# Graph message passing, then causal attention over product-key memory lookups

A Trainium2 kernel in raw Bass, and a series of changes to it. Each change is traced through the code, then its result is given.

For each of 16 batches the kernel normalizes `x`, passes messages through `adj` and forms `x2`; for each of 8 heads it then ranks product keys, gathers 16 table rows per token, combines them into keys and values, and adds causal attention projected by `wo` to `acc`, the last head writing its sum into `fin`. Each engine runs its own program, and on the tensor, scalar and vector engines `schedule` lays out the same nest: an outer loop over batches, an inner loop over pairs of heads, and a peeled last batch. A `step` attends with one head while the next head's `front`, `rank` and `choose` run, and the gpsimd queue gathers rows into `got`. Of eight PSUM tensors of one bank each, seven carry the tensor engine's results and `const_ps` holds a copy of the identity, and counting semaphores order every hand-over between engines. On the vector engine the semaphore `chain` orders dependent instructions, with thresholds counted while the code is traced and reset by `restart()`.

## The inputs

The reference program's inputs, by name, type and shape:

~~~text
x: float32 [16, 512, 128]
adj: int32 [16, 512, 512]
L0_gnn_W_msg: float32 [128, 128]
L0_gnn_W_upd: float32 [128, 128]
L0_gnn_bias: float32 [128]
L0_ffn_Wq_pk: float32 [128, 1024]
L0_ffn_pk_keys: float32 [2, 128, 8, 64]
L0_ffn_Wq: float32 [128, 1024]
L0_ffn_keys_table: float32 [131072, 128]
L0_ffn_values_table: float32 [131072, 128]
L0_ffn_Wo: float32 [1024, 128]
~~~

## The kernel

This version passes the check below.

~~~python
from concourse import bass, mybir
from concourse.alu_op_type import AluOpType as ALU
F32 = mybir.dt.float32
U32 = mybir.dt.uint32
I32 = mybir.dt.int32
ACT = mybir.ActivationFunctionType
AX = mybir.AxisListType
P = 128
B, N, D = 16, 512, 128
T = N // P
H = 8
SIDES, NKEYS, DKEY = 2, 128, 64
TOPK = 16
ROWS = NKEYS * NKEYS
STEPS = B * H
RUN = [TOPK // (i + 1) for i in range(TOPK)]
START = [sum(RUN[:i]) for i in range(TOPK)]
NCAND = sum(RUN)
GROUPS = []
for _i in range(TOPK):
    if GROUPS and RUN[GROUPS[-1][0]] == RUN[_i]:
        GROUPS[-1][1] += 1
    else:
        GROUPS.append([_i, 1])
LOWEST = -3.4e38
EPS = 1e-5
SCALE = float(D) ** -0.5
def program(nc, x, adj, w_msg, w_upd, bias, wqpk_t, keys_t, wq, table, wo, out):
    def sb(name, shape, dt=F32):
        return nc.alloc_sbuf_tensor(name, shape, dt)
    def pb(name):
        return nc.alloc_psum_tensor(name, [P, 512], F32)
    sem = nc.alloc_semaphore
    w_hu = sb("w_hu", [P, 2 * D])
    bias_all = sb("bias_all", [P, D])
    wqpk_sb = sb("wqpk_sb", [DKEY, SIDES * H * D])
    keys_sb = sb("keys_sb", [DKEY, SIDES * H * NKEYS])
    w_sim = sb("w_sim", [P, H * SIDES * NKEYS])
    wq_sb = sb("wq_sb", [P, H * D])
    wq_head = sb("wq_head", [P, D])
    wo_sb = sb("wo_sb", [P, H, D])
    ident = sb("ident", [P, P])
    mask = sb("mask", [P, N])
    iota_i = sb("iota_i", [P, NCAND], I32)
    iota_f = sb("iota_f", [P, NCAND])
    head_row = sb("head_row", [P, H])
    x_in = sb("x_in", [P, T, D])
    adj_i = sb("adj_i", [P, T, N], I32)
    adj_f = sb("adj_f", [P, T, N])
    stats = sb("stats", [P, T, 6])
    meanvar = sb("meanvar", [P, T, 2])
    var = sb("var", [P, T])
    sd = sb("sd", [P, T])
    rstd = sb("rstd", [P, T])
    rstd2 = sb("rstd2", [P, T])
    xn = sb("xn", [P, T, D])
    xnT = sb("xnT", [P, N])
    hu = sb("hu", [P, T, 2 * D + 1])
    deg = sb("deg", [P, T])
    degpos = sb("degpos", [P, T])
    upd = sb("upd", [P, T, D])
    x2 = sb("x2", [P, T, D])
    x2nT = sb("x2nT", [P, N])
    sim = sb("sim", [P, T, SIDES * NKEYS])
    sim_rest = sb("sim_rest", [P, 2 * SIDES, NKEYS])
    top_v = sb("top_v", [P, T, SIDES, TOPK])
    top_i = sb("top_i", [P, T, SIDES, TOPK], U32)
    top_f = sb("top_f", [P, T, SIDES, TOPK])
    cand = sb("cand", [P, T, NCAND])
    cand_rest = sb("cand_rest", [P, T, NCAND])
    cand_row = sb("cand_row", [P, T, NCAND])
    best = sb("best", [P, T, TOPK])
    place = sb("place", [P, T, TOPK], U32)
    onehot = sb("onehot", [P, T, TOPK, NCAND])
    gap = sb("gap", [P, T, TOPK])
    wexp = sb("wexp", [P, T, TOPK])
    wsum = sb("wsum", [P, T])
    rows = [sb(f"rows{i}", [P, T * TOPK], U32) for i in range(2)]
    wts = [sb(f"wts{i}", [P, T, TOPK]) for i in range(2)]
    qT = [sb(f"qT{i}", [P, N]) for i in range(2)]
    got = [sb(f"got{t}", [P, TOPK, 2 * D]) for t in range(T)]
    diag = [sb(f"diag{i}", [P, TOPK, P]) for i in range(2)]
    kv = sb("kv", [P, T, 2 * D])
    keyT = sb("keyT", [P, N])
    neg = sb("neg", [P, N])
    neg_max = sb("neg_max", [P, 1])
    prob = sb("prob", [P, N])
    prob_sum = sb("prob_sum", [P, 1])
    prob_inv = sb("prob_inv", [P, 1])
    probT = sb("probT", [P, N])
    headT = sb("headT", [P, P])
    acc = sb("acc", [P, T, D])
    fin = sb("fin", [P, T, D])
    front_ps = [pb("front_ps0"), pb("front_ps1")]
    comb_ps = [pb("comb_ps0"), pb("comb_ps1")]
    score_ps = pb("score_ps")
    probT_ps = pb("probT_ps")
    small_ps = pb("small_ps")
    const_ps = pb("const_ps")
    keyT_ps, headT_ps = (small_ps[:, i * P:(i + 1) * P] for i in range(2))
    proj_ps = probT_ps[:, 0:D]
    ident_ps = const_ps[:, 0:P]
    wts_loaded = sem("wts_loaded")
    x_loaded, adj_loaded, out_stored = sem("x_loaded"), sem("adj_loaded"), sem("out_stored")
    zeroed, consts = sem("zeroed"), sem("consts")
    setup_ps, setup_sb, setup_v = sem("setup_ps"), sem("setup_sb"), sem("setup_v")
    x_used, adj_cast = sem("x_used"), sem("adj_cast")
    var_ready, sd_ready = sem("var_ready"), sem("sd_ready")
    xn_ready, xnT_ready, xnT_copied = sem("xn_ready"), sem("xnT_ready"), sem("xnT_copied")
    hu_ready, hu_copied, msg_ready = sem("hu_ready"), sem("hu_copied"), sem("msg_ready")
    wq_ready, q_ready, q_copied = sem("wq_ready"), sem("q_ready"), sem("q_copied")
    sim_ready, sim_copied, sim_used = sem("sim_ready"), sem("sim_copied"), sem("sim_used")
    gap_ready, wexp_ready, rows_ready = sem("gap_ready"), sem("wexp_ready"), sem("rows_ready")
    gathered = [sem(f"gathered{t}") for t in range(T)]
    diag_ready, combined, kv_copied = sem("diag_ready"), sem("combined"), sem("kv_copied")
    keyT_ready, keyT_copied = sem("keyT_ready"), sem("keyT_copied")
    scored, neg_ready, prob_ready = sem("scored"), sem("neg_ready"), sem("prob_ready")
    probT_ready, probT_copied = sem("probT_ready"), sem("probT_copied")
    headT_ready, headT_copied = sem("headT_ready"), sem("headT_copied")
    projected, added = sem("projected"), sem("added")
    fin_ready, fin_free = sem("fin_ready"), sem("fin_free")
    chain = sem("chain")
    held = sem("held")
    def schedule(eng, setup, gnn, front, step):
        setup()
        gnn(0)
        front(0, 0, 0)
        with eng.Fori(0, B - 1) as b:
            with eng.Fori(0, H // 2 - 1) as i:
                step(b, i * 2, 0)
                step(b, i * 2 + 1, 1)
            step(b, H - 2, 0, gnn_too=True)
            step(b, H - 1, 1, last_head=True)
        with eng.Fori(0, H // 2 - 1) as i:
            step(B - 1, i * 2, 0)
            step(B - 1, i * 2 + 1, 1)
        step(B - 1, H - 2, 0)
        step(B - 1, H - 1, 1, last_head=True, last=True)
    block_ctx = nc.Block()
    block = block_ctx.__enter__()
    @block.sync
    def _(sp):
        def load_x(b):
            sp.dma_start(x_in[:, :, :], x[b].rearrange("(t p) d -> p t d", p=P)).then_inc(x_loaded, 16)
        def load_adj(b):
            sp.dma_start(adj_i[:, :, :], adj[b].rearrange("(t p) j -> p t j", p=P)).then_inc(adj_loaded, 16)
        def store(b):
            sp.dma_start(out[b].rearrange("(t p) d -> p t d", p=P), fin[:, :, :]).then_inc(out_stored, 16)
        load_x(0)
        load_adj(0)
        sp.dma_start(w_hu[:, 0:D], w_msg).then_inc(wts_loaded, 16)
        sp.dma_start(w_hu[:, D:2 * D], w_upd).then_inc(wts_loaded, 16)
        sp.dma_start(bias_all[:, :], bias.partition_broadcast(P)).then_inc(wts_loaded, 16)
        sp.dma_start(wqpk_sb[:, :], wqpk_t).then_inc(wts_loaded, 16)
        sp.dma_start(keys_sb[:, :], keys_t).then_inc(wts_loaded, 16)
        sp.dma_start(wq_sb[:, :], wq).then_inc(wts_loaded, 16)
        sp.dma_start(wo_sb[:, :, :], wo.rearrange("(h d) n -> d h n", d=D)).then_inc(wts_loaded, 16)
        sp.sem_inc(fin_free, 1)
        with sp.Fori(0, B - 1) as b:
            sp.wait_ge(x_used, b + 1)
            load_x(b + 1)
            sp.wait_ge(adj_cast, b + 1)
            load_adj(b + 1)
            sp.wait_ge(fin_ready, (b + 1) * T)
            store(b)
            sp.wait_ge(out_stored, (b + 1) * 16)
            sp.sem_inc(fin_free, 1)
        sp.wait_ge(fin_ready, B * T)
        store(B - 1)
        sp.wait_ge(out_stored, B * 16)
    @block.gpsimd
    def _(pool):
        pool.memset(ident[:, :], 0.0).then_inc(zeroed, 1)
        pool.memset(mask[:, :], 0.0).then_inc(zeroed, 1)
        pool.iota(iota_i[:, :], pattern=[[1, NCAND]], base=0, channel_multiplier=0).then_inc(consts, 1)
        pool.wait_ge(zeroed, 2)
        pool.affine_select(out=ident[:, :], in_=ident[:, :], compare_op=ALU.not_equal, fill=1.0, base=0,
                           pattern=[[-1, P]], channel_multiplier=1).then_inc(consts, 1)
        pool.affine_select(out=mask[:, :], in_=mask[:, :], compare_op=ALU.is_ge, fill=LOWEST, base=N - P,
                           pattern=[[-1, N]], channel_multiplier=1).then_inc(consts, 1)
        def step(s, par, first=False):
            pool.wait_ge(rows_ready, s + 1)
            pool.sem_inc(held, 1)
            for t in range(T):
                if not first:
                    pool.wait_ge(combined, s * T + (t + 1 - T))
                    pool.sem_inc(held, 1)
                for k in range(TOPK):
                    pool.indirect_dma_start(
                        out=got[t][:, k, :], out_offset=None, in_=table,
                        in_offset=bass.IndirectOffsetOnAxis(ap=rows[par][:, t * TOPK + k:t * TOPK + k + 1], axis=0),
                    ).then_inc(gathered[t], 16)
        step(0, 0, first=True)
        with pool.Fori(0, (STEPS - 2) // 2) as i:
            step(i * 2 + 1, 1)
            step(i * 2 + 2, 0)
        step(STEPS - 1, 1)
    @block.tensor
    def _(pe):
        def setup():
            pe.wait_ge(wts_loaded, 7 * 16)
            pe.wait_ge(consts, 3)
            for g in range(SIDES * H // 4):
                if g >= 2:
                    pe.wait_ge(setup_sb, g - 1)
                for j in range(4):
                    c = (g * 4 + j) * P
                    last = pe.matmul(front_ps[g % 2][:, j * P:(j + 1) * P], wqpk_sb[:, c:c + P],
                                     keys_sb[:, c:c + P], start=True, stop=True)
                last.then_inc(setup_ps, 1)
            pe.wait_ge(setup_sb, SIDES * H // 4)
            pe.wait_ge(setup_v, 1)
        def transpose_xn(n):
            pe.wait_ge(xn_ready, n + 1)
            for t in range(T):
                last = pe.transpose(front_ps[0][:, t * P:(t + 1) * P], xn[:, t, :], ident[:, :])
            last.then_inc(xnT_ready, 1)
        def gnn(b):
            if not isinstance(b, int):
                pe.wait_ge(q_copied, b * H)
                pe.wait_ge(sim_copied, b * H * 2)
            transpose_xn(b * 2)
            for i in range(2):
                if i == 0:
                    pe.wait_ge(xnT_copied, b * 2 + 1)
                for t in (2 * i, 2 * i + 1):
                    last = pe.matmul(front_ps[1 - i][:, (t % 2) * 2 * D:(t % 2 + 1) * 2 * D],
                                     xnT[:, t * P:(t + 1) * P], w_hu[:, :], start=True, stop=True)
                last.then_inc(hu_ready, 1)
            pe.wait_ge(adj_cast, b + 1)
            for i in range(2):
                pe.wait_ge(hu_copied, b * 2 + 2)
                for t in (2 * i, 2 * i + 1):
                    for j in range(T):
                        last = pe.matmul(front_ps[1 - i][:, (t % 2) * 2 * D:(t % 2) * 2 * D + D + 1],
                                         adj_f[:, j, t * P:(t + 1) * P], hu[:, j, 0:D + 1],
                                         start=(j == 0), stop=(j == T - 1))
                last.then_inc(msg_ready, 1)
            transpose_xn(b * 2 + 1)
        def front(b, h, par, first_head=False):
            f = b * H + h
            if first_head:
                pe.wait_ge(xnT_copied, b * 2 + 2)
            for i in range(2):
                if i == 0:
                    pe.wait_ge(q_copied, f)
                else:
                    pe.wait_ge(sim_copied, f * 2)
                for t in (2 * i, 2 * i + 1):
                    last = pe.matmul(front_ps[i][:, (t % 2) * 256:(t % 2 + 1) * 256], x2nT[:, t * P:(t + 1) * P],
                                     w_sim[:, bass.ds(h * 256, 256)], start=True, stop=True)
                last.then_inc(sim_ready, 1)
            pe.wait_ge(wq_ready, f + 1)
            pe.wait_ge(sim_copied, f * 2 + 1)
            pe.matmul(front_ps[0][:, :], wq_head[:, :], x2nT[:, :], start=True, stop=True).then_inc(q_ready, 1)
        def step(b, h, par, gnn_too=False, last_head=False, last=False):
            s = b * H + h
            if last_head and not last:
                front(b + 1, 0, 1 - par, first_head=True)
            elif not last:
                front(b, h + 1, 1 - par)
            def combine(t, k0, k1):
                if k0 == 0:
                    pe.wait_ge(gathered[t], s * (TOPK * 16) + TOPK * 16)
                    pe.wait_ge(diag_ready, s * T + t + 1)
                for k in range(k0, k1):
                    last = pe.matmul(comb_ps[t % 2][:, 0:2 * D], diag[t % 2][:, k, :], got[t][:, k, :],
                                     start=(k == 0), stop=(k == TOPK - 1))
                if k1 == TOPK:
                    last.then_inc(combined, 1)
            def key_transpose(t):
                pe.wait_ge(kv_copied, s * T + t + 1)
                pe.transpose(keyT_ps, kv[:, t, 0:D], ident[:, :]).then_inc(keyT_ready, 1)
            def scores(t):
                if t == 0:
                    pe.wait_ge(q_copied, s + 1)
                pe.wait_ge(keyT_copied, s * T + t + 1)
                pe.matmul(score_ps[:, 0:(t + 1) * P], qT[par][:, t * P:(t + 1) * P], keyT[:, 0:(t + 1) * P],
                          start=True, stop=True).then_inc(scored, 1)
            def prob_transpose(t):
                pe.wait_ge(prob_ready, s * T + t + 1)
                if t:
                    pe.wait_ge(added, s * T + t)
                for j in range(t + 1):
                    last = pe.transpose(probT_ps[:, j * P:(j + 1) * P], prob[:, j * P:(j + 1) * P], ident[:, :])
                last.then_inc(probT_ready, 1)
            def values(t):
                pe.wait_ge(probT_copied, s * T + t + 1)
                for j in range(t + 1):
                    last = pe.matmul(headT_ps, kv[:, j, D:2 * D], probT[:, j * P:(j + 1) * P],
                                     start=(j == 0), stop=(j == t))
                last.then_inc(headT_ready, 1)
            def project(t):
                pe.wait_ge(headT_copied, s * T + t + 1)
                pe.matmul(proj_ps, headT[:, :], wo_sb[:, bass.ds(h, 1), :].rearrange("p a n -> p (a n)"),
                          start=True, stop=True).then_inc(projected, 1)
            stages = (key_transpose, scores, prob_transpose, values, project)
            cuts = (0, 3, 5, 10, 13, TOPK)
            combine(0, 0, TOPK)
            for t in range(1, T):
                for stage, k0, k1 in zip(stages, cuts, cuts[1:]):
                    combine(t, k0, k1)
                    stage(t - 1)
                if t == 2 and gnn_too:
                    gnn(b + 1)
            for stage in stages:
                stage(T - 1)
        def first_front(b, h, par):
            front(b, h, par, first_head=True)
        schedule(pe, setup, gnn, first_front, step)
    @block.scalar
    def _(act):
        def copy(dst, src, scale=1.0):
            return act.activation(dst, src, ACT.Copy, scale=scale)
        def setup():
            for g in range(SIDES * H // 4):
                act.wait_ge(setup_ps, g + 1)
                copy(w_sim[:, g * 512:(g + 1) * 512], front_ps[g % 2][:, :]).then_inc(setup_sb, 1)
        def root(n):
            act.wait_ge(var_ready, n + 1)
            act.activation(sd[:, :], var[:, :], ACT.Sqrt).then_inc(sd_ready, 1)
        def gnn(b):
            act.wait_ge(adj_loaded, b * 16 + 16)
            copy(adj_f[:, :, :], adj_i[:, :, :]).then_inc(adj_cast, 1)
            root(b * 2)
            act.wait_ge(xnT_ready, b * 2 + 1)
            copy(xnT[:, :], front_ps[0][:, :]).then_inc(xnT_copied, 1)
            for i in range(2):
                act.wait_ge(hu_ready, b * 2 + i + 1)
                ps = front_ps[1 - i][:, :].rearrange("p (t c) -> p t c", t=2)
                copy(hu[:, 2 * i:2 * i + 2, 0:D], ps[:, :, 0:D])
                copy(hu[:, 2 * i:2 * i + 2, D + 1:], ps[:, :, D:2 * D]).then_inc(hu_copied, 1)
            root(b * 2 + 1)
            act.wait_ge(xnT_ready, b * 2 + 2)
            copy(x2nT[:, :], front_ps[0][:, :]).then_inc(xnT_copied, 1)
        def front(b, h, par, first=False):
            f = b * H + h
            act.wait_ge(q_ready, f)
            act.sem_inc(held, 1)
            copy(wq_head[:, :], wq_sb[:, bass.ds(h * D, D)]).then_inc(wq_ready, 1)
            for i in range(2):
                act.wait_ge(sim_ready, f * 2 + i + 1)
                if not first:
                    act.wait_ge(sim_used, f * 2 + (i - 1))
                copy(sim[:, 2 * i:2 * i + 2, :], front_ps[i][:, :]).then_inc(sim_copied, 1)
            act.wait_ge(q_ready, f + 1)
            copy(qT[par][:, :], front_ps[0][:, :], scale=SCALE).then_inc(q_copied, 1)
        def weights(f):
            act.wait_ge(gap_ready, f + 1)
            act.activation(wexp[:, :, :], gap[:, :, :], ACT.Exp).then_inc(wexp_ready, 1)
        def first_front(b, h, par):
            front(b, h, par, first=True)
            weights(b * H + h)
        def step(b, h, par, gnn_too=False, last_head=False, last=False):
            s = b * H + h
            if last_head and not last:
                front(b + 1, 0, 1 - par)
            elif not last:
                front(b, h + 1, 1 - par)
            def take_kv(t):
                act.wait_ge(combined, s * T + t + 1)
                copy(kv[:, t, :], comb_ps[t % 2][:, 0:2 * D]).then_inc(kv_copied, 1)
            def take_keyT(t):
                act.wait_ge(keyT_ready, s * T + t + 1)
                copy(keyT[:, t * P:(t + 1) * P], keyT_ps).then_inc(keyT_copied, 1)
            def exponent(t):
                act.wait_ge(neg_ready, s * T + t + 1)
                act.activation(prob[:, 0:(t + 1) * P], neg[:, 0:(t + 1) * P], ACT.Exp, bias=neg_max[:, :],
                               scale=-1.0, accum_out=prob_sum[:, :]).then_inc(prob_ready, 1)
            def take_probT(t):
                act.wait_ge(probT_ready, s * T + t + 1)
                copy(probT[:, 0:(t + 1) * P], probT_ps[:, 0:(t + 1) * P]).then_inc(probT_copied, 1)
            def take_headT(t):
                act.wait_ge(headT_ready, s * T + t + 1)
                copy(headT[:, :], headT_ps).then_inc(headT_copied, 1)
            def attend(t):
                take_keyT(t)
                exponent(t)
                take_probT(t)
                take_headT(t)
            for t in range(T):
                if t:
                    attend(t - 1)
                take_kv(t)
                if t == 1 and not last:
                    weights(s + 1)
                if t == 2 and gnn_too:
                    gnn(b + 1)
            attend(T - 1)
        schedule(act, setup, gnn, first_front, step)
    @block.vector
    def _(dve):
        count = [0]
        def link(instruction):
            instruction.then_inc(chain, 1)
            count[0] += 1
            return count[0]
        def after(n):
            dve.wait_ge(chain, n)
        def restart():
            after(count[0])
            dve.sem_clear(chain)
            count[0] = 0
        def setup():
            dve.wait_ge(consts, 3)
            dve.tensor_copy(ident_ps, ident[:, :])
            dve.tensor_copy(iota_f[:, :], iota_i[:, :])
            for h in range(H):
                dve.memset(head_row[:, h:h + 1], float(h * ROWS))
            n = link(dve.memset(hu[:, :, D:D + 1], 1.0))
            after(n)
            dve.sem_inc(setup_v, 1)
            restart()
        def layernorm(src, n):
            for t in range(T):
                a = link(dve.bn_stats(stats[:, t, :], src[:, t, :]))
            for t in range(T):
                after(a - T + 1 + t)
                c = link(dve.bn_aggr(meanvar[:, t, :], stats[:, t, :]))
            after(c)
            dve.tensor_scalar(var[:, :], meanvar[:, :, 1], EPS, None, ALU.add).then_inc(var_ready, 1)
            dve.wait_ge(sd_ready, n + 1)
            after(link(dve.reciprocal(rstd[:, :], sd[:, :])))
            after(link(dve.tensor_tensor(rstd2[:, :], rstd[:, :], rstd[:, :], ALU.mult)))
            after(link(dve.tensor_tensor(rstd2[:, :], rstd2[:, :], var[:, :], ALU.mult)))
            after(link(dve.tensor_scalar(rstd2[:, :], rstd2[:, :], -0.5, 1.5, ALU.mult, ALU.add)))
            after(link(dve.tensor_tensor(rstd[:, :], rstd[:, :], rstd2[:, :], ALU.mult)))
            for t in range(T):
                a = link(dve.tensor_scalar(xn[:, t, :], src[:, t, :], meanvar[:, t, 0:1], rstd[:, t:t + 1],
                                           ALU.subtract, ALU.mult))
            after(a)
            dve.sem_inc(xn_ready, 1)
        def gnn(b):
            restart()
            dve.wait_ge(x_loaded, b * 16 + 16)
            dve.sem_inc(held, 1)
            layernorm(x_in, b * 2)
            for i in range(2):
                dve.wait_ge(msg_ready, b * 2 + i + 1)
                ps = front_ps[1 - i][:, :].rearrange("p (t c) -> p t c", t=2)
                d, g = deg[:, 2 * i:2 * i + 2], degpos[:, 2 * i:2 * i + 2]
                a = link(dve.tensor_scalar(d, ps[:, :, D], 1.0, None, ALU.max))
                c = link(dve.tensor_scalar(g, ps[:, :, D], 0.0, None, ALU.is_gt))
                after(a)
                after(link(dve.reciprocal(d, d)))
                after(link(dve.tensor_tensor(d, d, g, ALU.mult)))
                for t in (2 * i, 2 * i + 1):
                    a = link(dve.scalar_tensor_tensor(upd[:, t, :], ps[:, t % 2, 0:D], deg[:, t:t + 1],
                                                      hu[:, t, D + 1:], ALU.mult, ALU.add))
            after(a)
            after(link(dve.tensor_tensor(upd[:, :, :], upd[:, :, :],
                                         bias_all[:, :].unsqueeze(1).broadcast_to([P, T, D]), ALU.add)))
            after(link(dve.scalar_tensor_tensor(x2[:, :, :], upd[:, :, :], 0.0, x_in[:, :, :], ALU.max, ALU.add)))
            dve.sem_inc(x_used, 1)
            if isinstance(b, int):
                link(dve.tensor_copy(acc[:, :, :], x2[:, :, :]))
            layernorm(x2, b * 2 + 1)
        def rank(f, i):
            dve.wait_ge(sim_copied, f * 2 + i + 1)
            dve.sem_inc(held, 1)
            lanes = [(2 * i + u, p, 2 * u + p) for u in range(2) for p in range(SIDES)]
            full = [sim[:, t, p * NKEYS:(p + 1) * NKEYS] for t, p, _ in lanes]
            rest = [sim_rest[:, r, :] for _, _, r in lanes]
            for n in range(5):
                for (t, p, r), src, left in zip(lanes, full, rest):
                    v, ix = top_v[:, t, p, :], top_i[:, t, p, :]
                    if n:
                        after(count[0] - len(lanes) + 1)
                    if n == 0:
                        link(dve.max(v[:, 0:8], src))
                    if n == 1:
                        link(dve.max_index(ix[:, 0:8], v[:, 0:8], src))
                    if n == 2:
                        link(dve.match_replace(left, v[:, 0:8], src, LOWEST))
                    if n == 3:
                        link(dve.max(v[:, 8:16], left))
                    if n == 4:
                        link(dve.max_index(ix[:, 8:16], v[:, 8:16], left))
            after(count[0])
            dve.sem_inc(sim_used, 1)
        def choose(f, h, par):
            a = link(dve.tensor_copy(top_f[:, :, 0, :], top_i[:, :, 0, :]))
            c = link(dve.tensor_scalar(top_f[:, :, 1, :], top_i[:, :, 1, :], float(NKEYS),
                                       head_row[:, bass.ds(h, 1)], ALU.mult, ALU.add))
            for dst, src in ((cand, top_v), (cand_row, top_f)):
                for i, n in GROUPS:
                    w = RUN[i]
                    if src is top_f:
                        after(c)
                    o = dst[:, :, START[i]:START[i] + n * w].rearrange("p t (a w) -> p t a w", a=n)
                    link(dve.tensor_tensor(o, src[:, :, 0, i:i + n].unsqueeze(3).broadcast_to([P, T, n, w]),
                                           src[:, :, 1, 0:w].unsqueeze(2).broadcast_to([P, T, n, w]), ALU.add))
            after(count[0])
            for n in range(5):
                for t in range(T):
                    if n:
                        after(count[0] - T + 1)
                    v, ix = best[:, t, :], place[:, t, :]
                    if n == 0:
                        link(dve.max(v[:, 0:8], cand[:, t, :]))
                    if n == 1:
                        link(dve.max_index(ix[:, 0:8], v[:, 0:8], cand[:, t, :]))
                    if n == 2:
                        link(dve.match_replace(cand_rest[:, t, :], v[:, 0:8], cand[:, t, :], LOWEST))
                    if n == 3:
                        link(dve.max(v[:, 8:16], cand_rest[:, t, :]))
                    if n == 4:
                        link(dve.max_index(ix[:, 8:16], v[:, 8:16], cand_rest[:, t, :]))
                if n == 3:
                    after(count[0])
                    dve.tensor_tensor(gap[:, :, :], best[:, :, :], best[:, :, 0:1].broadcast_to([P, T, TOPK]),
                                      ALU.subtract).then_inc(gap_ready, 1)
            after(count[0])
            flat = onehot[:, :, :, :].rearrange("p t k c -> p (t k) c")
            n = T * TOPK
            after(link(dve.tensor_tensor(
                flat, place[:, :, :].rearrange("p t k -> p (t k)").unsqueeze(2).broadcast_to([P, n, NCAND]),
                iota_f[:, :].unsqueeze(1).broadcast_to([P, n, NCAND]), ALU.is_equal)))
            after(link(dve.tensor_tensor(onehot[:, :, :, :], onehot[:, :, :, :],
                                         cand_row[:, :, :].unsqueeze(2).broadcast_to([P, T, TOPK, NCAND]), ALU.mult)))
            with nc.allow_low_precision(reason="the sum of one row number and zeros"):
                dve.tensor_reduce(rows[par][:, :], flat, AX.X, ALU.add).then_inc(rows_ready, 1)
            dve.wait_ge(wexp_ready, f + 1)
            after(link(dve.tensor_reduce(wsum[:, :], wexp[:, :, :], AX.X, ALU.add)))
            after(link(dve.reciprocal(wsum[:, :], wsum[:, :])))
            after(link(dve.tensor_tensor(wts[par][:, :, :], wexp[:, :, :],
                                         wsum[:, :].unsqueeze(2).broadcast_to([P, T, TOPK]), ALU.mult)))
        def first_front(b, h, par):
            rank(b * H + h, 0)
            rank(b * H + h, 1)
            choose(b * H + h, h, par)
            restart()
        def step(b, h, par, gnn_too=False, last_head=False, last=False):
            s = b * H + h
            def weigh(t):
                if t >= 2:
                    dve.wait_ge(combined, s * T + t - 1)
                dve.tensor_tensor(diag[t % 2][:, :, :], ident_ps.unsqueeze(1).broadcast_to([P, TOPK, P]),
                                  wts[par][:, t, :].unsqueeze(2).broadcast_to([P, TOPK, P]),
                                  ALU.mult).then_inc(diag_ready, 1)
            def negate(t):
                dve.wait_ge(scored, s * T + t + 1)
                dve.sem_inc(held, 1)
                n = (t + 1) * P
                dve.tensor_tensor_reduce(out=neg[:, 0:n], in0=score_ps[:, 0:n], in1=mask[:, N - n:N], scale=-1.0,
                                         scalar=-LOWEST, op0=ALU.add, op1=ALU.min,
                                         accum_out=neg_max[:, :]).then_inc(neg_ready, 1)
            def add(t):
                dve.wait_ge(prob_ready, s * T + t + 1)
                a = link(dve.reciprocal(prob_inv[:, :], prob_sum[:, :]))
                dve.wait_ge(projected, s * T + t + 1)
                after(a)
                if last_head:
                    if t == 0:
                        dve.wait_ge(fin_free, b + 1)
                    a = link(dve.scalar_tensor_tensor(fin[:, t, :], proj_ps, prob_inv[:, :], acc[:, t, :],
                                                      ALU.mult, ALU.add))
                    after(a)
                    dve.sem_inc(fin_ready, 1)
                    dve.sem_inc(added, 1)
                    if not last:
                        link(dve.tensor_copy(acc[:, t, :], x2[:, t, :]))
                else:
                    a = link(dve.scalar_tensor_tensor(acc[:, t, :], proj_ps, prob_inv[:, :], acc[:, t, :],
                                                      ALU.mult, ALU.add))
                    after(a)
                    dve.sem_inc(added, 1)
            weigh(0)
            weigh(1)
            if not last:
                rank(s + 1, 0)
            negate(0)
            add(0)
            weigh(2)
            if not last:
                rank(s + 1, 1)
                choose(s + 1, 0 if last_head else h + 1, 1 - par)
            negate(1)
            add(1)
            if gnn_too:
                gnn(b + 1)
            weigh(3)
            negate(2)
            add(2)
            negate(3)
            add(3)
            restart()
        schedule(dve, setup, gnn, first_front, step)
    block_ctx.__exit__(None, None, None)
def kernel(x, adj, L0_gnn_W_msg, L0_gnn_W_upd, L0_gnn_bias, L0_ffn_Wq_pk, L0_ffn_pk_keys, L0_ffn_Wq,
           L0_ffn_keys_table, L0_ffn_values_table, L0_ffn_Wo):
    import numpy as np
    import concourse.bacc as bacc
    from concourse.bass_utils import run_bass_kernel_spmd as run
    c = np.ascontiguousarray
    wqpk = np.asarray(L0_ffn_Wq_pk).reshape(D, SIDES, H, DKEY)
    keys = np.asarray(L0_ffn_pk_keys)
    arrays = {
        "x": c(x), "adj": c(adj), "w_msg": c(L0_gnn_W_msg), "w_upd": c(L0_gnn_W_upd), "bias": c(L0_gnn_bias),
        "wqpk_t": c(wqpk.transpose(3, 2, 1, 0).reshape(DKEY, H * SIDES * D)),
        "keys_t": c(keys.transpose(3, 2, 0, 1).reshape(DKEY, H * SIDES * NKEYS)),
        "wq": c(L0_ffn_Wq),
        "table": c(np.concatenate([np.asarray(L0_ffn_keys_table), np.asarray(L0_ffn_values_table)], axis=1)),
        "wo": c(L0_ffn_Wo),
    }
    nc = bacc.Bacc("TRN2", target_bir_lowering=False, num_devices=1)
    args = [nc.dram_tensor(f"in_{n}", a.shape, mybir.dt.from_np(a.dtype), kind="ExternalInput").ap()
            for n, a in arrays.items()]
    out = nc.dram_tensor("out", (B, N, D), F32, kind="ExternalOutput").ap()
    program(nc, *args, out)
    r = run(nc, [{f"in_{n}": a for n, a in arrays.items()}], core_ids=[0])
    return np.asarray(r.results[0]["out"])
~~~

## The check

Each version is built for the chip and then run in the instruction-level simulator with its race detector on. The run must end, and the outputs must be finite and agree with the reference within bounds. A version can fail by a data race (a PSUM bank conflict among them), a semaphore race, a deadlock, NaN or inf, wrong values, a read of memory that it has not written, or a refusal by the build. The simulator fills memory that was never written with NaN and refuses most reads of bytes that still belong to an earlier tile.

## Change 1, to the kernel above

~~~diff
--- before.py
+++ after.py
@@ -155,7 +155,6 @@
         sp.dma_start(keys_sb[:, :], keys_t).then_inc(wts_loaded, 16)
         sp.dma_start(wq_sb[:, :], wq).then_inc(wts_loaded, 16)
         sp.dma_start(wo_sb[:, :, :], wo.rearrange("(h d) n -> d h n", d=D)).then_inc(wts_loaded, 16)
-        sp.sem_inc(fin_free, 1)
         with sp.Fori(0, B - 1) as b:
             sp.wait_ge(x_used, b + 1)
             load_x(b + 1)
@@ -163,8 +162,6 @@
             load_adj(b + 1)
             sp.wait_ge(fin_ready, (b + 1) * T)
             store(b)
-            sp.wait_ge(out_stored, (b + 1) * 16)
-            sp.sem_inc(fin_free, 1)
         sp.wait_ge(fin_ready, B * T)
         store(B - 1)
         sp.wait_ge(out_stored, B * 16)
@@ -552,7 +549,7 @@
                 after(a)
                 if last_head:
                     if t == 0:
-                        dve.wait_ge(fin_free, b + 1)
+                        dve.wait_ge(out_stored, b * 16)
                     a = link(dve.scalar_tensor_tensor(fin[:, t, :], proj_ps, prob_inv[:, :], acc[:, t, :],
                                                       ALU.mult, ALU.add))
                     after(a)
~~~

The change removes the `fin_free` increments and the per-iteration `out_stored` wait from the sync engine, and makes `add` wait for `out_stored` to reach `b * 16` before it writes `fin`. Two things are to be checked: whether `out_stored` at `b * 16` means every earlier `store` has finished reading `fin`, and whether each `store` is still issued only after all `T` tiles of `fin` are written.

`store(b)` adds 16 to `out_stored`, and nothing else raises it. The Trainium skill's page "DMA: Bandwidth & Descriptors" states that only the full 16 means all of a transfer's data has landed, and that two transfers in flight on one semaphore can mix their counts. Here tile 0 of `fin` for batch `b` waits for `b * 16`, tiles 1 to 3 follow it on the vector engine, and `store(b)` needs all four. Each store is therefore issued after all earlier ones have ended, so `b * 16` means exactly `b` finished stores: 0 for the first batch, 240 for the last.

Each `dve.sem_inc(fin_ready, 1)` follows `after(a)` on the instruction that wrote the tile, four times per batch. `sp.wait_ge(fin_ready, (b + 1) * T)` still precedes `store(b)`, and the next batch cannot add to that count until this store has ended.

`store(b - 1)` needs only `x_used` and `adj_cast` at `b` and `fin_ready` at `b * T`, all raised earlier on the other engines, so the new wait closes no circle.

Verdict: it passes the check.

Result: the version passed the check.

## Change 2, on top of change 1

~~~diff
--- before.py
+++ after.py
@@ -117,8 +117,7 @@
     scored, neg_ready, prob_ready = sem("scored"), sem("neg_ready"), sem("prob_ready")
     probT_ready, probT_copied = sem("probT_ready"), sem("probT_copied")
     headT_ready, headT_copied = sem("headT_ready"), sem("headT_copied")
-    projected, added = sem("projected"), sem("added")
-    fin_ready, fin_free = sem("fin_ready"), sem("fin_free")
+    projected, added, fin_ready = sem("projected"), sem("added"), sem("fin_ready")
     chain = sem("chain")
     held = sem("held")
     def schedule(eng, setup, gnn, front, step):
@@ -276,8 +275,6 @@
                           start=True, stop=True).then_inc(scored, 1)
             def prob_transpose(t):
                 pe.wait_ge(prob_ready, s * T + t + 1)
-                if t:
-                    pe.wait_ge(added, s * T + t)
                 for j in range(t + 1):
                     last = pe.transpose(probT_ps[:, j * P:(j + 1) * P], prob[:, j * P:(j + 1) * P], ident[:, :])
                 last.then_inc(probT_ready, 1)
~~~

The change drops the wait on `added` from `prob_transpose` and deletes the `fin_free` semaphore. Two things are to be checked: whether the path through `negate`, `neg_ready` and `prob_ready` orders each write of `probT_ps` after the `add` that reads `proj_ps` for the preceding tile, and whether no remaining line uses `fin_free`.

`proj_ps` is `probT_ps[:, 0:D]`, and its only reader is the `scalar_tensor_tensor` in `add`. Both branches of `add` follow that instruction with `after(a)`, so the read has ended before the vector engine goes on. In its program `add(t - 1)` stands before `negate(t)`, and `add(3)` of one step stands before `negate(0)` of the next. `negate(t)` raises `neg_ready` to `s * T + t + 1`, `exponent(t)` waits for that and raises `prob_ready`, and `prob_transpose(t)` waits for `prob_ready`. Each write of `probT_ps` therefore comes after the preceding tile's read, for `t` equal to 0 as well. The scalar engine's read in `take_probT(t - 1)` is closed earlier still, by the `probT_copied` wait in `values(t - 1)`.

`fin_free` had two increments on the sync engine and one wait in `add`. In the version it starts from none of the three is left: `add` waits on `out_stored`. The line that created the semaphore was its last mention, and the new line still creates `projected`, `added` and `fin_ready`.

Verdict: it passes the check.

Result: the version passed the check.

## Change 3, on top of change 2

~~~diff
--- before.py
+++ after.py
@@ -299,9 +299,7 @@
                     gnn(b + 1)
             for stage in stages:
                 stage(T - 1)
-        def first_front(b, h, par):
-            front(b, h, par, first_head=True)
-        schedule(pe, setup, gnn, first_front, step)
+        schedule(pe, setup, gnn, front, step)
     @block.scalar
     def _(act):
         def copy(dst, src, scale=1.0):
@@ -578,7 +576,6 @@
             add(2)
             negate(3)
             add(3)
-            restart()
         schedule(dve, setup, gnn, first_front, step)
     block_ctx.__exit__(None, None, None)
 def kernel(x, adj, L0_gnn_W_msg, L0_gnn_W_upd, L0_gnn_bias, L0_ffn_Wq_pk, L0_ffn_pk_keys, L0_ffn_Wq,
~~~

The change passes `front` itself to `schedule` on the tensor engine in place of `first_front`, and removes the `restart()` that ended the vector engine's `step`. Two things are to be checked: whether the first `front` reads `x2nT` only after the scalar engine has written it, and whether the `chain` thresholds fixed while the code is traced match the value of `chain` in every loop iteration.

`schedule` calls `front(0, 0, 0)`, and the default `first_head=False` skips `pe.wait_ge(xnT_copied, b * 2 + 2)`. The only wait left before the first matmuls is `q_copied` at 0, which is already met. Just before, `transpose_xn(1)` wrote `front_ps[0]` and raised `xnT_ready` to 2, on which the scalar engine runs `copy(x2nT[:, :], front_ps[0][:, :])`. The tensor engine does not wait for that copy: its matmuls for tiles 0 and 1 read `x2nT` and write columns 0 to 511 of `front_ps[0]`. A scalar read and tensor writes of one bank are unordered, and `x2nT` can be read before it is written. The Trainium skill's page "PSUM — Partial Sum Buffer" states that such accesses collide and that the hardware does not arbitrate.

`first_front` on the vector engine leaves `chain` at 0, and the inner body traces two steps of 89 links, so thresholds run up to 178. The second trip starts at 178 with every threshold already met, so `max_index` is not held for `max`. That is a second fault, but the first `front` precedes every loop.

Verdict: it fails with a data race.

Result: the version failed with a data race.

~~~text
PsumBankConflict: PSUM bank conflict (core 0): Activation READ(front_ps0) and the earlier PE WRITE(front_ps0) both use PSUM bank 0, partitions 0-31, and nothing orders them: the earlier instruction is PE instruction #46 and engine Activation is only synchronized with PE instructions through #44. Two engines may not access one 2048-byte PSUM bank within the same 32-partition quadrant at the same time, reads included and whether or not their bytes overlap (here partitions 0-127 on PE and 0-127 on Activation): the bank is one single-ported RAM per partition and the hardware does not arbitrate. On trn2 the NEFF runs to completion and NRT reports TRAINIUM_NC_ERROR_TYPE_PSUM_COLLISION (NRT_EXEC_COMPLETED_WITH_ERR, code 1004), a colliding read can return corrupted data and a colliding Activation or DVE write is mostly dropped; measured for every pairing of a PE write, an Activation read or write and a DVE read or write in one block, clean across quadrants and across banks. Order the two with a semaphore wait, or put them on different banks. (neuron-cc's scheduler fences such pairs, in a pass concourse does not run; Tile serializes the accesses to each PSUM bank.)
[cut]
~~~

## Change 4, on top of change 2

~~~diff
--- before.py
+++ after.py
@@ -97,8 +97,7 @@
     probT_ps = pb("probT_ps")
     small_ps = pb("small_ps")
     const_ps = pb("const_ps")
-    keyT_ps, headT_ps = (small_ps[:, i * P:(i + 1) * P] for i in range(2))
-    proj_ps = probT_ps[:, 0:D]
+    keyT_ps, headT_ps, proj_ps = (small_ps[:, i * P:(i + 1) * P] for i in range(3))
     ident_ps = const_ps[:, 0:P]
     wts_loaded = sem("wts_loaded")
     x_loaded, adj_loaded, out_stored = sem("x_loaded"), sem("adj_loaded"), sem("out_stored")
~~~

The change moves `proj_ps` from the first columns of `probT_ps` to a third slice of `small_ps`, beside `keyT_ps` and `headT_ps`. Two things are to be checked: whether the tensor and scalar engines stay out of the `small_ps` bank while `add` reads `proj_ps`, and whether each `project` overwrites `proj_ps` only after the preceding tile's `add` has read it.

`small_ps` is 512 fp32 columns, one full bank, and now holds `keyT_ps`, `headT_ps` and `proj_ps`. `add(t)` reads `proj_ps` after `projected`, while the tensor engine goes on to `key_transpose(t + 1)`, which writes the same bank and waits only for `kv_copied`. For tiles 1 and 2 that transpose stands behind `combine(2, 0, 3)` or `combine(3, 0, 3)`, whose `diag_ready` wait needs `weigh(2)` or `weigh(3)`; the vector engine issues those after `add(0)` and `add(1)` have ended.

`key_transpose(3)` has no such `combine` in front of it. Its `kv_copied` leads back through `combined` to `weigh(3)`, and through `attend(2)`, which precedes `take_kv(3)` on the scalar engine, to `negate(2)`; both stand before `add(2)`. So after `project(2)` the tensor engine can write `keyT_ps` while `add(2)` reads `proj_ps`, and no semaphore separates the two. They share bank and partitions, although their columns differ.

`project(t)` itself follows `prob_transpose(t)`, whose `prob_ready` depends on `negate(t)`, issued after `add(t - 1)` has ended, so the overwrite of `proj_ps` is ordered. The bank collision in tile 3 remains.

Verdict: it fails with a data race.

Result: the version failed with a data race.

~~~text
PsumBankConflict: PSUM bank conflict (core 0): PE WRITE(small_ps) and the earlier DVE READ(small_ps) both use PSUM bank 6, partitions 0-31, and nothing orders them: the earlier instruction is DVE instruction #244 and engine PE is only synchronized with DVE instructions through #242. Two engines may not access one 2048-byte PSUM bank within the same 32-partition quadrant at the same time, reads included and whether or not their bytes overlap (here partitions 0-127 on DVE and 0-127 on PE): the bank is one single-ported RAM per partition and the hardware does not arbitrate. On trn2 the NEFF runs to completion and NRT reports TRAINIUM_NC_ERROR_TYPE_PSUM_COLLISION (NRT_EXEC_COMPLETED_WITH_ERR, code 1004), a colliding read can return corrupted data and a colliding Activation or DVE write is mostly dropped; measured for every pairing of a PE write, an Activation read or write and a DVE read or write in one block, clean across quadrants and across banks. Order the two with a semaphore wait, or put them on different banks. (neuron-cc's scheduler fences such pairs, in a pass concourse does not run; Tile serializes the accesses to each PSUM bank.)
[cut]
~~~

## Change 5, on top of change 2

~~~diff
--- before.py
+++ after.py
@@ -275,6 +275,7 @@
                           start=True, stop=True).then_inc(scored, 1)
             def prob_transpose(t):
                 pe.wait_ge(prob_ready, s * T + t + 1)
+                pe.wait_ge(added, s * T + t)
                 for j in range(t + 1):
                     last = pe.transpose(probT_ps[:, j * P:(j + 1) * P], prob[:, j * P:(j + 1) * P], ident[:, :])
                 last.then_inc(probT_ready, 1)
@@ -286,6 +287,7 @@
                 last.then_inc(headT_ready, 1)
             def project(t):
                 pe.wait_ge(headT_copied, s * T + t + 1)
+                pe.wait_ge(added, s * T + t)
                 pe.matmul(proj_ps, headT[:, :], wo_sb[:, bass.ds(h, 1), :].rearrange("p a n -> p (a n)"),
                           start=True, stop=True).then_inc(projected, 1)
             stages = (key_transpose, scores, prob_transpose, values, project)
@@ -526,6 +528,7 @@
             restart()
         def step(b, h, par, gnn_too=False, last_head=False, last=False):
             s = b * H + h
+            restart()
             def weigh(t):
                 if t >= 2:
                     dve.wait_ge(combined, s * T + t - 1)
@@ -534,7 +537,6 @@
                                   ALU.mult).then_inc(diag_ready, 1)
             def negate(t):
                 dve.wait_ge(scored, s * T + t + 1)
-                dve.sem_inc(held, 1)
                 n = (t + 1) * P
                 dve.tensor_tensor_reduce(out=neg[:, 0:n], in0=score_ps[:, 0:n], in1=mask[:, N - n:N], scale=-1.0,
                                          scalar=-LOWEST, op0=ALU.add, op1=ALU.min,
~~~

The change adds waits on `added` to `prob_transpose` and `project`, adds a `restart()` at the start of the vector engine's `step`, and removes the `held` increment from `negate`. Two things are to be checked: whether the wait on `scored` can stand directly before `tensor_tensor_reduce`, and whether no `chain` increment is outstanding when the added `restart()` clears `chain` on any loop path.

`held` is only ever incremented; no line waits on it. With the increment gone, `dve.wait_ge(scored, s * T + t + 1)` stands directly before `tensor_tensor_reduce`, the next instruction on that engine and the reader of `score_ps`. The Trainium skill's page "PSUM — Partial Sum Buffer" calls the vector queue strict FIFO, so the reduce cannot pass the wait. The old contents of `neg` are also done with, because `add(t - 1)`, or the preceding step's `add(3)` for tile 0, waited for `prob_ready` before `negate(t)`.

`first_front` and every `step` end with `restart()`, which waits for `count[0]`, 89 links in an ordinary step and 93 in the outer loop's last-head step, then clears `chain` and the count. No `link` lies between that clear and the added `restart()`, on entry, back edge or exit alike. The added one traces `after(0)` and clears a `chain` that is already 0 with nothing outstanding.

The waits on `added` at `s * T + t` need `add(t - 1)`, or the preceding step's `add(3)` for tile 0. Either stands before `negate(t)`, on which `prob_ready` for tile `t` already depends, so neither wait can close a circle.

Verdict: it passes the check.

Result: the version passed the check.

## Change 6, to the kernel above

~~~diff
--- before.py
+++ after.py
@@ -279,8 +279,7 @@
                           start=True, stop=True).then_inc(scored, 1)
             def prob_transpose(t):
                 pe.wait_ge(prob_ready, s * T + t + 1)
-                if t:
-                    pe.wait_ge(added, s * T + t)
+                pe.wait_ge(added, s * T + t)
                 for j in range(t + 1):
                     last = pe.transpose(probT_ps[:, j * P:(j + 1) * P], prob[:, j * P:(j + 1) * P], ident[:, :])
                 last.then_inc(probT_ready, 1)
~~~

The change makes `prob_transpose` wait on `added` for every tile, where before it skipped that wait at `t` equal to 0. Two things are to be checked: whether the vector engine can bring `added` to `s * T` without anything that follows the waiting `prob_transpose`, and whether the threshold at `t` equal to 0 is right in the first step and across the loops' iterations.

At `t` equal to 0 the new threshold is `s * T`, which the vector engine reaches with `add(3)` of the preceding step. That `add` waits for `prob_ready` and `projected` at `s * T`, and `project(3)` is the last stage of that step on the tensor engine, ahead of the waiting transpose. In a last-head step `add(0)` also waits for `fin_free`, which sync raises once at the start and then after each batch's store but the last; the preceding batch's store needs only `x_used`, `adj_cast` and `fin_ready` counts that were raised before this step. Moreover `prob_transpose(0)` first waits for `prob_ready` at `s * T + 1`, which needs `negate(0)`, and `negate(0)` stands after the preceding `add(3)` and its `dve.sem_inc(added, 1)`. The new wait finds its count already there.

`added` is never cleared, and each branch of `add` raises it exactly once, so a step adds 4. With `s = b * H + h`, the first step asks for 0 and passes at once. The pairs `i * 2` and `i * 2 + 1`, then `H - 2` and `H - 1`, visit `s` from 0 to 127 in order, so each step starts from a count of `s * T`, up to 508.

Verdict: it passes the check.

Result: the version passed the check.
